# A change to a kernel

A Trainium2 kernel in raw Bass. Each change is traced through the code before it is run; then its result is given, and at the end why.

## The inputs

From the reference program:

~~~python
kernel_name = 'mk_lm_tower_d1_tok_ids512_r4_daef56'
~~~

The reference program's inputs, by name, type and shape:

~~~text
x: int32 [16, 256]
fside_BS_position: float32 [16, 256]
L0_tok_embeddings: float32 [3072, 128]
L0_tok_centers: float32 [3072]
L0_tok_log_variances: float32 [3072]
L0_attn_W_DQ: float32 [128, 64]
L0_attn_W_UQ: float32 [64, 256]
L0_attn_W_QR: float32 [64, 256]
L0_attn_W_DKV: float32 [128, 128]
L0_attn_W_UK: float32 [128, 64]
L0_attn_W_UV: float32 [128, 128]
L0_attn_W_KR: float32 [128, 64]
L0_attn_W_VR: float32 [128, 512]
L0_attn_W_O: float32 [512, 128]
L0_attn_q_ln_w: float32 [64]
L0_attn_kv_ln_w: float32 [128]
L0_attn_q_head_norm_w: float32 [64]
L0_attn_k_head_norm_w: float32 [64]
L0_ffn_w1: float32 [64, 128, 256]
L0_ffn_b1: float32 [64, 256]
L0_ffn_w2: float32 [64, 256, 128]
L0_ffn_b2: float32 [64, 128]
L0_ffn_router_w: float32 [128, 64]
L0_ffn_router_b: float32 [64]
~~~

## The kernel

This version passes the check below. Parts that the changes do not touch are left out, as marked.

~~~python
from contextlib import ExitStack
from dataclasses import dataclass
import numpy as np
import concourse.bass as bass
from concourse import mybir
F32 = mybir.dt.float32
F32R = mybir.dt.float32r
I32 = mybir.dt.int32
ACT = mybir.ActivationFunctionType
ALU = mybir.AluOpType
AX = mybir.AxisListType
P = 128
BATCH, SEQ, DIM = 16, 256, 128
TOKENS = BATCH * SEQ
# ... lines 15 to 19 left out
HEADS, KV, HD, DN, DR = 8, 2, 64, 32, 32
GROUP = HEADS // KV
LQ, LKV = 64, 128
EXPERTS, HIDDEN, ACTIVE = 64, 256, 42
DROPPED = EXPERTS - ACTIVE
# ... lines 25 to 28 left out
GT = 512
GROUPS = 4
SWEEP_TOKENS = GROUPS * GT
SWEEPS = TOKENS // SWEEP_TOKENS
WRING = 4
SPLIT_EARLY = 2
EARLY = GROUPS
NORM_PARTS = (slice(0, 16), slice(16, 24), slice(24, 32))
ROUNDS_OF_CHOICE = [(taken, op) for taken in range(0, DROPPED, 8) for op in ("max", "marks", "take")
                    if op != "marks" or DROPPED - taken < 8]
PARTS = 2
BLOCKS = 24
# ... lines 41 to 48 left out
HRING = 3
# ... lines 50 to 55 left out
LOW_AT, MIDDLE_AT, HIGH_AT = 34816, 53760, 135680
LATE_AT, TABLE_AT = 201984, 214272
def after(eng, sem, value):
    if not isinstance(value, int) or value > 0:
        eng.wait_ge(sem, value)
def hold(eng, sem, value):
    eng.wait_ge(sem, value)
    if not isinstance(value, int):
# ... lines 64 to 83 left out
def in_range(t, n):
    return not isinstance(t, int) or 0 <= t < n
def lm_tower(nc, tok, pos, emb, centers, logvar, w_dq, w_uq, w_qr, w_dkv, w_uk, w_uv, w_kr, w_vr, w_o,
# ... lines 87 to 92 left out
    with ExitStack() as whole:
# ... lines 94 to 101 left out
        rstd = keep("rstd", [P, TILES])
        ones = keep("ones", [P, P])
        with ExitStack() as attention:
# ... lines 105 to 125 left out
            mixed = part("mixed", [P, HRING, QUAD, DIM])
# ... lines 127 to 130 left out
            with ExitStack() as tower:
                flag = tower.enter_context(nc.sbuf_tensor("flag", [1, 1], I32))
                e = embed_buffers(nc, tower)
                npos = tower.enter_context(nc.sbuf_tensor("npos", [P, TILES], F32))
# ... lines 135 to 137 left out
                spent, flag_of = embed_by_block(nc, tok, pos, centers, logvar, emb, e, ident, ones, ones_row, causal,
                                                npos, wsum, rsum, source, flag, by_slot, mixed, mixed_rows, stored,
# ... lines 140 to 143 left out
            with ExitStack() as mid:
# ... lines 145 to 151 left out
                neg_max = mid.enter_context(nc.sbuf_tensor("neg_max", [P, 4, HEADS], F32))
                rowsum = mid.enter_context(nc.sbuf_tensor("rowsum", [P, 4, HEADS], F32))
# ... lines 154 to 156 left out
                tile_copied = mid.enter_context(nc.semaphore("tile_copied"))
                low = Place(nc, LOW_AT)
                middle = Place(nc, MIDDLE_AT)
                high = Place(nc, HIGH_AT)
                f = expert_buffers(nc, mid, low, high)
# ... lines 162 to 164 left out
                comb_t = middle("comb_t", [EXPERTS, TOKENS])
                gelu_out = high("gelu_out", [P, 4, HIDDEN // P, GT])
                weighed = high("weighed", [P, 2, GT])
                y_sum = high("y_sum", [P, SWEEPS, GROUPS, GT])
                loader = ExpertLoads(f, comb_t, comb_rows, w1, b1, w2, b2)
                def make_router(ps_x, ps_l, ps_c):
                    return routing(nc, mid, Place(nc, middle.at), high, ps_x, ps_l, ps_c, h, ident, ones_row,
                                   router_rev, router_b_rev, mv, rstd, x_hi, x_lo, comb_t, y_sum, f, b_t)
                last_heads = front(nc, block, mid, h, ident, ones, w, w_loaded, wsum, rsum, source, late_s, late_in,
                                   e["table"], mixed, mixed_rows, stored, rows_back, qk, v_all, rms, rms_ready, res_added, tile_copied)
# ... lines 175 to 177 left out
                route(block, router, qk_normed, y_ready, mv_copied, comb_t, comb_rows, f, loader)
                experts(nc, block, mid, middle, high, h, ident, x_hi, x_lo, f, loader, b_t, gelu_out, weighed, y_sum,
                        router, out)
def load_attention(sp, w, loaded, w_dq, w_uq, w_qr, w_dkv, w_uk, w_uv, w_kr, w_vr, w_o, q_ln, kv_ln, q_hn, k_hn,
# ... lines 182 to 195 left out
    for g in range(KV):
        heads_of = slice(g * GROUP, (g + 1) * GROUP)
        cols = slice(heads_of.start * DN, heads_of.stop * DN)
# ... lines 199 to 202 left out
        for lat in (slice(0, LQ), slice(LQ, 2 * LQ)):
            load(w["q_in"][lat, :, g, 0:DN], w_uq[:, cols].rearrange("k (j n) -> k j n", n=DN))
            load(w["q_in"][lat, :, g, DN:HD], w_qr[:, cols].rearrange("k (j n) -> k j n", n=DR))
# ... lines 206 to 227 left out
def store_mixed(sp, mixed, rows, i, stored):
    sp.dma_start(rows[slot_rows(0, i), :].rearrange("(p s) d -> p s d", p=P), mixed[:, i % HRING]
                 ).then_inc(stored[i % HRING], 16)
def embed_by_block(nc, tok, pos, centers, logvar, emb, e, ident, ones, ones_row, causal, npos, wsum, rsum, source, flag,
                   by_slot, mixed, mixed_rows, stored, scattered, late_s, late_in, load_weights):
    QUADS = TILES // QUAD
    table = e["table"]
    with ExitStack() as ctx:
        def sb(name, shape, dt=F32):
            return ctx.enter_context(nc.sbuf_tensor("b_" + name, shape, dt))
        def sem(name):
            handle = ctx.enter_context(nc.semaphore("b_" + name))
            numbers.append(handle.num)
            return handle
# ... lines 242 to 285 left out
        ps_b = ctx.enter_context(nc.psum_tensor("b_ps_b", [P, 512], F32))
# ... lines 287 to 333 left out
        def _(sp):
# ... lines 335 to 352 left out
            for i in range(LOADS_OF_HALF):
                sp.wait_ge(mixed_copied, i + 1)
                store_mixed(sp, mixed, mixed_rows[0], i, stored)
# ... lines 356 to 392 left out
        def _(act):
            act.wait_ge(blocks_in, 32)
            act.activation(block_exp[:], blocks[:, 1, :], ACT.Exp, scale=-1.0).then_inc(block_expd, 1)
            def squares(q):
# ... lines 397 to 399 left out
                for k in range(QUAD):
                    t = q * QUAD + k
                    last = act.activation(square[:, q % 2, k, :], of_tile(q, k)[:, 0:P], ACT.Square,
                                          bias=npos[:, t:t + 1])
# ... lines 404 to 412 left out
            def copy_mixed(i):
# ... lines 414 to 416 left out
                act.activation(mixed[:, i % HRING].rearrange("p s d -> p (s d)"), ps_mixed[:], ACT.Copy
# ... lines 418 to 432 left out
        def _(dve):
# ... lines 434 to 531 left out
            low, high, weakest = (over_tiles(ps_b[:, edges_at][:, k * BLOCKS:(k + 1) * BLOCKS]) for k in range(3))
            position = over_blocks(tokpos[:, 1, :])
            dve.tensor_tensor(far[:], low, position, ALU.subtract)
            link(dve.tensor_tensor(beyond[:], position, high, ALU.subtract))
# ... lines 536 to 551 left out
        def _(pe):
# ... lines 553 to 582 left out
            def mix(i):
                pe.wait_ge(copied, i + 1)
                after(pe, mixed_copied, i)
                for s in range(QUAD):
                    last = pe.matmul(ps_mixed[:, s * DIM:(s + 1) * DIM], gauss_t[:, i % 2, s * P:(s + 1) * P],
                                     table[:, i * QUAD + s, :], start=True, stop=True)
                last.then_inc(mixed_ready, 1)
            pe.wait_ge(table_in, 16)
            turn(0)
            for i in range(LOADS_OF_HALF):
# ... lines 593 to 598 left out
                mix(i)
# ... lines 600 to 602 left out
def embed_general(nc, block, signals, e, h, ident, npos, wsum_out, rsum_out, source, mixed_rows, stored, flag_of, spent):
# ... lines 604 to 606 left out
    with ExitStack() as ctx:
        def sb(name, shape, dt=F32):
            return ctx.enter_context(nc.sbuf_tensor("g_" + name, shape, dt))
        def sem(name):
            return signals.enter_context(nc.semaphore("g_" + name))
# ... lines 612 to 640 left out
        def _(act):
            def square(t, r):
                if in_range(t, TILES):
                    after(act, chosen, t - (RING - 1))
                    act.activation(z[:, r, :], cent[:], ACT.Square, bias=npos[:, bass.ds(t, 1)]).then_inc(squared, 1)
# ... lines 646 to 659 left out
            def body(act):
                act.activation(neg_prec[:], neg_prec[:], ACT.Exp, scale=-1.0).then_inc(prec_exp, 1)
# ... lines 662 to 683 left out
        def _(dve):
# ... lines 685 to 696 left out
            def step(t, r):
# ... lines 698 to 706 left out
                if not isinstance(t, int) or t >= 3:
# ... lines 708 to 744 left out
def front(nc, block, signals, h, ident, ones, w, w_loaded, wsum, rsum, source, late_s, late_in, table, mixed,
# ... lines 746 to 758 left out
    with ExitStack() as ctx:
        def sb(name, shape, dt=F32):
            return ctx.enter_context(nc.sbuf_tensor("p_" + name, shape, dt))
        def sem(name):
            return signals.enter_context(nc.semaphore("p_" + name))
# ... lines 764 to 769 left out
        rstd = sb("rstd", [P, 2, QUAD])
        shift = sb("shift", [P, 2, QUAD])
        warm = sb("warm", [P, 1])
        halves = sb("halves", [P, 2])
        xn = sb("xn", [P, QUAD, DIM])
# ... lines 775 to 804 left out
        ln_ready = sem("ln_ready")
# ... lines 806 to 855 left out
        def _(sp):
            for i in range(LOADS_OF_HALF):
                sp.wait_ge(late_copied, i + 1)
                store_mixed(sp, mixed, mixed_rows[1], i, stored)
# ... lines 860 to 871 left out
        def _(act):
# ... lines 873 to 876 left out
            def norm_x(q):
                if in_range(q, QUADS):
                    act.wait_ge(ln_ready, q + 1)
                    after(act, x_turned, q)
                    for k in range(QUAD):
                        last = act.activation(xn[:, k, :], h[:, q * QUAD + k, :], ACT.Identity,
                                              scale=rstd[:, q % 2, k:k + 1], bias=shift[:, q % 2, k:k + 1])
                    last.then_inc(x_normed, 1)
            def copy_x(q):
                if in_range(q, QUADS):
                    act.wait_ge(x_turned, q + 1)
                    act.activation(x_t[:, q % 2], ps_xkv[:], ACT.Copy).then_inc(x_copied, 1)
# ... lines 889 to 900 left out
            def copy_tile(n):
                if in_range(n, TILES):
# ... lines 903 to 910 left out
                    act.activation(qk[:, t, HEADS:NH, 0:DN], k_nope, ACT.Copy, scale=rms_of)
                    act.activation(qk[:, t, HEADS:NH, DN:HD], k_rope, ACT.Copy)
                    act.activation(v_all[:, t, :], ps_rkv[:, b, RES_COLS:RES_COLS + KV_COLS][:, V_AT], ACT.Copy,
                                   scale=rms_of).then_inc(tile_copied, 1)
# ... lines 915 to 919 left out
            def copy_late_mixed(i):
                act.wait_ge(late_mixed, i + 1)
                act.wait_ge(stored[i % HRING], 16 * (STORES_OF_HALF + i // HRING))
                act.activation(mixed[:, i % HRING].rearrange("p s d -> p (s d)"), ps_rkv[:, 1 + i % 2, :], ACT.Copy
# ... lines 924 to 926 left out
            for i in range(LOADS_OF_HALF):
# ... lines 928 to 932 left out
                if i == LOADS_OF_HALF - 1:
                    copy_x(0)
# ... lines 935 to 937 left out
            for s in range(QUADS + 1):
# ... lines 939 to 946 left out
                copy_x(s + 1)
# ... lines 948 to 952 left out
        def _(dve):
# ... lines 954 to 966 left out
            def deviations(q):
                if in_range(q, QUADS):
                    b = q % 2
                    dve.wait_ge(x_rooted, q + 1)
                    link(dve.reciprocal(rstd[:, b], x_root[:, b]))
                    dve.scalar_tensor_tensor(out=shift[:, b], in0=mean_var[:, b, :, 0], scalar=-1.0, in1=rstd[:, b],
                                             op0=ALU.mult, op1=ALU.mult).then_inc(ln_ready, 1)
# ... lines 974 to 1046 left out
        def _(pe):
# ... lines 1048 to 1070 left out
            def turn_x(q):
                if in_range(q, QUADS):
                    pe.wait_ge(x_normed, q + 1)
                    after(pe, c_copied, q)
                    for k in range(QUAD):
                        last = pe.transpose(ps_xkv[:, k * P:(k + 1) * P], xn[:, k, :], ident[:])
                    last.then_inc(x_turned, 1)
# ... lines 1078 to 1116 left out
            for i in range(LOADS_OF_HALF):
                if i + 1 < LOADS_OF_HALF:
                    turn_late(i + 1)
                else:
                    turn_x(0)
                mix_late(i)
            for s in range(QUADS + 1):
# ... lines 1124 to 1128 left out
                turn_x(s + 1)
# ... lines 1130 to 1137 left out
def attend(nc, block, signals, h, ident, causal, w_out, k_scale, qk, v_all, rms, rms_ready, res_added, tile_copied, qkn, v_s, q_t,
           k_t, neg_max, rowsum, rinv, mv, make_router, last_head_sums, last_head_roots, last_head_rms):
    UNITS = 2 * BATCH
    FIRST_EXPS = 5
    LAST = UNITS + 1
    with ExitStack() as ctx:
        def sb(name, shape, dt=F32):
            return ctx.enter_context(nc.sbuf_tensor(name, shape, dt))
        def sem(name):
            return signals.enter_context(nc.semaphore(name))
        sm = sb("sm", [P, 4, HEADS, SEQ])
        p_t = sb("p_t", [P, 2, HEADS, P])
# ... lines 1150 to 1158 left out
        router = make_router(banks_s[0:2], banks_s[2:4], banks_p)
# ... lines 1160 to 1171 left out
        p_turned = sem("p_turned")
        p_copied = sem("p_copied")
        mixed = sem("mixed")
# ... lines 1175 to 1180 left out
        def blocks_before(u, r):
            whole = u // 2 if isinstance(u, int) else (u - r % 2) // 2
# ... lines 1183 to 1192 left out
        def _(act):
            def copy_k(u, r):
                if in_range(u, UNITS):
                    q, s = r % 2, r // 2 % 2
                    act.wait_ge(k_turned, u + 1)
                    act.activation(k_t[:, s, q * P:(q + 1) * P], ps_ko[:, 0, :], ACT.Copy, scale=k_scale[:, 0:1]
                                   ).then_inc(k_copied, 1)
            def copy_p(u, r, k):
                if in_range(u, UNITS):
                    act.wait_ge(p_turned, blocks_before(u, r) + k + 1)
                    act.activation(p_t[:, k], ps_p[:], ACT.Copy).then_inc(p_copied, 1)
            def exps(u, r, heads_of):
                if in_range(u, UNITS):
# ... lines 1206 to 1208 left out
                    for n in heads_of:
                        last = act.activation(sm[:, r, n, 0:keys], sm[:, r, n, 0:keys], ACT.Exp,
                                              bias=neg_max[:, r, n:n + 1], accum_out=rowsum[:, r, n:n + 1])
# ... lines 1212 to 1217 left out
            def step(u, r):
                copy_p(u - 4, r, 0)
# ... lines 1220 to 1223 left out
                if r % 2:
                    copy_p(u - 4, r, 1)
                exps(u - 1, (r - 1) % 4, range(0, FIRST_EXPS))
                if isinstance(u, int) and u == 0:
                    last_head_roots(act)
            copy_k(0, 0)
            all_steps(act, step)
            copy_p(UNITS - 3, 1, 0)
            exps(UNITS - 1, 3, range(FIRST_EXPS, HEADS))
            copy_mv(UNITS - 8)
# ... lines 1234 to 1246 stand in the diff
        @block.gpsimd
        def _(pool):
            def norm_qk(u, r):
                if in_range(u, UNITS):
                    after(pool, q_turned, u - 1)
                    pool.tensor_tensor(qkn[:, r % 2], qk[:, u], rms[:, bass.ds(u, 1), :]
                                       .rearrange("p a n -> p (a n)").unsqueeze(2).broadcast_to([P, NH, HD]),
                                       ALU.mult).then_inc(qk_normed, 1)
            def copy_v(u, r):
                if in_range(u, UNITS):
                    q, s = r % 2, r // 2 % 2
                    after(pool, mixed, u - 2 - q)
# ... lines 1259 to 1266 left out
            def step(u, r):
# ... lines 1268 to 1270 left out
                if isinstance(u, int) and u == UNITS - 1:
                    pool.wait_ge(mv_copied, NORM_PARTS[0].stop // 4)
                    router.roots(pool, 0)
# ... lines 1274 to 1279 left out
            router.split_bias(pool)
            norm_p(UNITS - 1, 3)
            copy_v(UNITS - 1, 3)
            router.low_x(pool, 0)
            router.low_x(pool, 1)
            pool.wait_ge(mv_copied, NORM_PARTS[1].stop // 4)
            router.roots(pool, 1)
            router.norm_late(pool, 4)
            router.norm_late(pool, 5)
            router.low_x(pool, 2)
            router.weigh_early(pool, 0)
            router.low_x(pool, 3)
            pool.wait_ge(mv_copied, NORM_PARTS[2].stop // 4)
            router.roots(pool, 2)
            router.norm_late(pool, 6)
            router.norm_late(pool, 7)
        @block.vector
        def _(dve):
# ... lines 1298 to 1301 left out
            def copy_o(u):
                if in_range(u, UNITS):
                    dve.wait_ge(mixed, u + 1)
# ... lines 1305 to 1322 left out
            def maximum(u, r):
                if in_range(u, UNITS):
                    dve.wait_ge(masked, u + 1)
                    dve.tensor_reduce(neg_max[:, r, :], sm[:, r, :, 0:(r % 2 + 1) * P], AX.X, ALU.max, negate=True
                                      ).then_inc(max_ready, 1)
# ... lines 1328 to 1331 left out
            def statistics(u, slot):
                if in_range(u, UNITS):
                    hold(dve, y_added, u + 1)
                    if not isinstance(u, int) or u > 0:
# ... lines 1336 to 1341 left out
            def step(u, r):
                copy_o(u - 5)
                copy_q(u, r)
                maximum(u - 1, (r - 1) % 4)
# ... lines 1346 to 1352 left out
                    statistics(u - 5, (r - 5) % 4)
                if isinstance(u, int) and u == 0:
                    last_head_sums(dve)
                if isinstance(u, int) and u == 1:
                    last_head_rms(dve)
# ... lines 1358 to 1384 stand in the diff
            add_y(UNITS - 1)
            statistics(UNITS - 1, 3)
        @block.tensor
        def _(pe):
            def project_out(u):
# ... lines 1390 to 1395 left out
            def turn_p(u, r, k):
                if in_range(u, UNITS):
                    if k == 0:
                        pe.wait_ge(p_normed, u + 1)
                    after(pe, p_copied, blocks_before(u, r) + k)
                    for n in range(HEADS):
                        last = pe.transpose(ps_p[:, n, :], sm[:, r, n, k * P:(k + 1) * P], ident[:])
                    last.then_inc(p_turned, 1)
# ... lines 1404 to 1418 left out
            def mix(u, r):
                if in_range(u, UNITS):
                    q, s = r % 2, r // 2 % 2
                    if in_range(u + 5, UNITS):
                        pe.wait_ge(k_copied, u + 6)
                    else:
                        pe.wait_ge(o_copied, u)
                    pe.wait_ge(v_ready, u + 1)
                    for k in range(q + 1):
                        pe.wait_ge(p_copied, blocks_before(u, r) + k + 1)
                        for g in range(KV):
                            at = slice(g * HD, (g + 1) * HD)
                            last = pe.matmul(ps_ko[at, :, :].rearrange("p j q -> p (j q)"), v_s[:, s, k, at],
                                             p_t[:, k, g * GROUP:(g + 1) * GROUP, :].rearrange("p j q -> p (j q)"),
                                             start=(k == 0), stop=(k == q))
                    last.then_inc(mixed, 1)
# ... lines 1435 to 1445 left out
            def step(u, r):
                v = u - 4
                turn_p(v, r, 0)
                turn_k(u + 1, (r + 1) % 4)
                score(u, r)
                if r % 2:
                    turn_p(v, r, 1)
                project_out(u - 5)
                mix(v, r)
# ... lines 1455 to 1459 left out
            all_steps(pe, step)
            turn_p(UNITS - 3, 1, 0)
            project_out(UNITS - 4)
            pe.wait_ge(masked, UNITS)
            router.turn_x(pe, 0)
# ... lines 1465 to 1477 stand in the diff
            mix(UNITS - 1, 3)
            project_out(UNITS - 1)
        return router, qk_normed, y_ready, mv_copied
class Place:
    def __init__(self, nc, at):
# ... lines 1483 to 1487 left out
        handle = self.nc.alloc_sbuf_tensor_at(name, shape, dt, offset=self.at)
        self.at = self.at + (size + 31) // 32 * 32
        return handle
@dataclass
class Routing:
# ... lines 1493 to 1498 stand in the diff
    first_exps: object
    second_exps: object
# ... lines 1501 to 1506 stand in the diff
    choose_rounds: object
    choose_round: object
    choose_end: object
    copy_b1: object
    turn_x: object
    logit: object
    turn_b1: object
    turn_comb: object
    hi_ready: object
    x_used: object
    exp_one: object
    b1_copied: object
    comb_copied: object
def routing(nc, signals, sb, lasting, ps_x, ps_l, ps_c, h, ident, ones_row, router_rev, router_b_rev, mv, rstd, x_hi,
            x_lo, comb_t, y_sum, f, b_t):
    QT = GT // P
# ... lines 1523 to 1529 stand in the diff
    rb = sb("rb", [1, EXPERTS])
    rb_hi = sb("rb_hi", [1, EXPERTS], F32R)
    rb_lo = sb("rb_lo", [1, EXPERTS], F32R)
    ones_r = sb("ones_r", [1, P], F32R)
    xn = sb("r_xn", [P, XN, QT, DIM])
    x_s = sb("x_s", [P, 2, GT])
    neg_max = sb("r_neg_max", [P, 2, QT])
    e1 = sb("e1", [P, 2, QT, EXPERTS])
    s1 = sb("s1", [P, 2, QT])
    r1 = sb("r1", [P, QT])
    neg_p_early = sb("neg_p", [P, 2, QT, EXPERTS])
    e2_early = sb("e2", [P, 2, QT, EXPERTS])
    comb = lasting("comb", [P, 2, QT, EXPERTS])
    left = lasting("left", [P, QT, EXPERTS])
    low = lasting("low", [P, QT, 8])
    top = lasting("top", [P, 2, QT, EXPERTS])
    s2 = lasting("s2", [P, QT])
    r2 = lasting("r2", [P, 2, QT])
    power = lasting("r_power", [P, TILES])
    var_eps = lasting("r_var_eps", [P, TILES])
    neg_mean = lasting("r_neg_mean", [P, TILES])
    shift = lasting("r_shift", [P, TILES])
    half_group = QT * EXPERTS
    loads = sem("r_loads")
    bias_step = sem("r_bias_step")
    bias_ready = sem("r_bias_ready")
# ... lines 1556 to 1561 stand in the diff
    hi_ready = sem("hi_ready")
    x_used = sem("x_used")
    logits = sem("logits")
    max_ready = sem("r_max_ready")
    exp_one = sem("exp_one")
    p_step = sem("p_step")
# ... lines 1568 to 1572 left out
    comb_turned = sem("comb_turned")
    comb_copied = sem("comb_copied")
    b1_turned = sem("b1_turned")
    b1_copied = sem("b1_copied")
    def cols(q):
        return slice(q * GT, (q + 1) * GT)
    def kept(early, group, q):
        if q < EARLY:
            return early[:, q % 2]
        at = slice((q - EARLY) % 2 * half_group, ((q - EARLY) % 2 + 1) * half_group)
        return y_sum[:, SWEEPS - 1, group + (q - EARLY) // 2, at].rearrange("p (k e) -> p k e", k=QT)
# ... lines 1584 to 1587 left out
    def spread(of_tile):
        return of_tile.unsqueeze(2).broadcast_to([P, QT, EXPERTS])
    def load_router(sp):
        sp.dma_start(rw[:], router_rev).then_inc(loads, 16)
        sp.dma_start(rb[:], router_b_rev.rearrange("(a n) -> a n", a=1)).then_inc(loads, 16)
    def split_bias(pool):
# ... lines 1594 to 1598 left out
    def roots(pool, part):
        at = NORM_PARTS[part]
        pool.memset(power[:, at], -0.5)
        pool.tensor_scalar(neg_mean[:, at], mv[:, at, 0], -1.0, None, ALU.mult)
        pool.tensor_scalar(var_eps[:, at], mv[:, at, 1], LN_EPS, None, ALU.add).then_inc(root_step, 1)
        pool.wait_ge(root_step, 2 * part + 1)
# ... lines 1605 to 1617 stand in the diff
        pool.wait_ge(turned, q - XN + 1)
        for k in range(QT):
            t = q * QT + k
            last = pool.tensor_scalar(xn[:, q % XN, k, :], h[:, t, :], rstd[:, t:t + 1], shift[:, t:t + 1], ALU.mult,
                                      ALU.add)
        last.then_inc(normed_late, 1)
    def copy_x(act, q):
        if in_range(q, QUADS):
            b = q % 2
            act.wait_ge(turned, q + 1)
            after(act, x_used, q - 1)
            act.activation(x_s[:, b], ps_x[b], ACT.Copy).then_inc(x_copied, 1)
            act.activation(x_hi[:, cols(q)], ps_x[b], ACT.Copy).then_inc(hi_ready, 1)
    def first_exps(act, q):
        if in_range(q, QUADS):
            b = q % 2
            act.wait_ge(max_ready, q + 1)
            for k in range(QT):
                last = act.activation(e1[:, b, k, :], ps_l[b][:, k * EXPERTS:(k + 1) * EXPERTS], ACT.Exp,
                                      bias=neg_max[:, b, k:k + 1], accum_out=s1[:, b, k:k + 1])
            last.then_inc(exp_one, 1)
    def second_exps(act, q):
        if in_range(q, QUADS):
            act.wait_ge(p_ready, q + 1)
            act.activation(e2(q), neg_p(q), ACT.Exp, scale=-1.0).then_inc(exp_two, 1)
    def weigh_early(pool, q):
        b = q % 2
        pool.wait_ge(r2_ready, q + 1)
        after(pool, comb_turned, q - 1)
        pool.tensor_tensor(comb[:, b], top[:, b], spread(r2[:, b]), ALU.mult).then_inc(comb_ready, 1)
    def weigh(act, q):
        if in_range(q, QUADS):
            b = q % 2
            act.wait_ge(r2_ready, q + 1)
            after(act, comb_turned, q - 1)
            for k in range(QT):
                last = act.activation(comb[:, b, k, :], top[:, b, k, :], ACT.Copy, scale=r2[:, b, k:k + 1])
            last.then_inc(comb_ready, 1)
    def copy_comb(act, q):
# ... lines 1657 to 1662 stand in the diff
                           ).then_inc(x_used, 1)
    def maximum(dve, q):
        if in_range(q, QUADS):
            b = q % 2
            dve.wait_ge(logits, q + 1)
            dve.tensor_reduce(neg_max[:, b], ps_l[b][:, 0:QT * EXPERTS].rearrange("p (k e) -> p k e", k=QT),
                              AX.X, ALU.max, negate=True).then_inc(max_ready, 1)
    def probabilities(dve, q):
        if in_range(q, QUADS):
            b = q % 2
            dve.wait_ge(exp_one, q + 1)
            dve.reciprocal(r1[:], s1[:, b]).then_inc(p_step, 1)
            dve.wait_ge(p_step, q + 1)
            dve.scalar_tensor_tensor(out=neg_p(q), in0=e1[:, b], scalar=-1.0, in1=spread(r1[:]), op0=ALU.mult,
                                     op1=ALU.mult).then_inc(p_ready, 1)
    def choose_round(dve, q, n):
        taken, op = ROUNDS_OF_CHOICE[n]
        before = q * (2 * len(ROUNDS_OF_CHOICE) + 2)
# ... lines 1681 to 1684 left out
        for half, tiles in enumerate((range(0, QT // 2), range(QT // 2, QT))):
# ... lines 1686 to 1695 left out
    def choose_end(dve, q):
        b, rounds = q % 2, len(ROUNDS_OF_CHOICE)
        before = q * (2 * rounds + 2)
        dve.wait_ge(top_step, before + 2 * rounds)
        dve.wait_ge(exp_two, q + 1)
        dve.scalar_tensor_tensor(out=top[:, b], in0=left[:], scalar=MARK, in1=e2(q), op0=ALU.is_gt,
                                 op1=ALU.mult).then_inc(top_step, 1)
        dve.wait_ge(top_step, before + 2 * rounds + 1)
        dve.tensor_reduce(s2[:], top[:, b], AX.X, ALU.add).then_inc(top_step, 1)
        dve.wait_ge(top_step, before + 2 * rounds + 2)
        dve.reciprocal(r2[:, b], s2[:]).then_inc(r2_ready, 1)
    def choose_rounds(dve, q, first, stop):
        for n in range(first, stop):
            choose_round(dve, q, n)
    def copy_b1(dve):
        dve.wait_ge(b1_turned, 1)
        dve.tensor_copy(b_t[:], ps_c[1][:, 0:(HC + 1) * EXPERTS].rearrange("p (c e) -> p c e", c=HC + 1)
                        ).then_inc(b1_copied, 1)
    def turn_x(pe, q):
# ... lines 1715 to 1722 stand in the diff
            last.then_inc(turned, 1)
    def logit(pe, q):
        if in_range(q, QUADS):
            b = q % 2
            pe.wait_ge(bias_ready, 1)
            after(pe, exp_one, q - 1)
            for n, part in enumerate((rb_hi, rb_lo)):
                pe.matmul(ps_l[b][:, 0:QT * EXPERTS], ones_r[:],
                          part[:].unsqueeze(1).broadcast_to([1, QT, EXPERTS]), start=(n == 0), stop=False)
            pe.wait_ge(x_copied, q + 1)
            for k in range(QT):
                last = pe.matmul(ps_l[b][:, k * EXPERTS:(k + 1) * EXPERTS], x_s[:, b, k * P:(k + 1) * P], rw[:],
                                 start=False, stop=(k == QT - 1))
            last.then_inc(logits, 1)
    def turn_b1(pe):
        pe.wait_ge(f["b1_in"], 16)
        pe.wait_ge(f["b2_in"], 16)
        for c in range(HC):
            pe.transpose(ps_c[1][:, c * EXPERTS:(c + 1) * EXPERTS], f["b1_rows"][:, c * P:(c + 1) * P],
                         ident[0:EXPERTS, 0:EXPERTS])
        last = pe.transpose(ps_c[1][:, HC * EXPERTS:(HC + 1) * EXPERTS], f["b2_rows"][:], ident[0:EXPERTS, 0:EXPERTS])
        last.then_inc(b1_turned, 1)
    def turn_comb(pe, q):
        if in_range(q, QUADS):
            after(pe, comb_copied, q - 1)
            pe.wait_ge(comb_ready, q + 1)
# ... lines 1749 to 1756 stand in the diff
    @block.sync
    def _(sp):
        sp.wait_ge(qk_normed, TILES)
        router.load_router(sp)
        loader.biases(sp)
        sp.wait_ge(y_ready, TILES)
        for r in range(WRING):
            loader.weights(sp, r, r)
        for q in range(EARLY):
            loader.write_rows(sp, router, q)
            sp.wait_ge(f["rows_out"], 16 * (q + 1))
            for r in range(WRING):
                loader.first_row(sp, r, q)
# ... lines 1770 to 1789 stand in the diff
        router.second_exps(act, 7)
    @block.gpsimd
    def _(pool):
        def early_weights(r):
            round_weights(pool, f, r, r, 32)
            rest_of_weights(pool, f, r, f["hi_copied"], r + 1)
        early_weights(0)
        router.weigh_early(pool, 1)
        router.low_x(pool, 4)
        early_weights(1)
        router.low_x(pool, 5)
        router.weigh_early(pool, 2)
        router.low_x(pool, 6)
        router.low_x(pool, 7)
        router.weigh_early(pool, 3)
# ... lines 1805 to 1848 stand in the diff
    return {
        "w_raw": low("w_raw", [P, WRING, 2, HIDDEN]),
        "w_hi": low("w_hi", [P, WRING, 2, HIDDEN], F32R),
        "w_lo": high("w_lo", [P, WRING, 2, HIDDEN], F32R),
        "c_row": high("c_row", [P, WRING, SWEEP_TOKENS]),
# ... lines 1854 to 1865 left out
class ExpertLoads:
    def __init__(self, f, comb_t, comb_rows, w1, b1, w2, b2):
        self.f, self.comb_t, self.comb_rows, self.w1, self.b1, self.w2, self.b2 = f, comb_t, comb_rows, w1, b1, w2, b2
# ... lines 1869 to 1876 left out
    def write_rows(self, sp, router, q):
        at = slice(q * GT, (q + 1) * GT)
        sp.wait_ge(router.comb_copied, q + 1)
        sp.dma_start(self.comb_rows[:, at], self.comb_t[:, at]).then_inc(self.f["rows_out"], 16)
# ... lines 1881 to 1894 left out
def experts(nc, block, signals, middle, high, h, ident, x_hi, x_lo, f, loader, b_t, gelu_out, weighed, y_sum, router,
            out):
    LAG = 4
    RING = LAG
    GELUS = 4
    YS = 2
    STEPS = GROUPS * EXPERTS
    BODY = GROUPS * WRING
    ROUNDS = EXPERTS // WRING
    BODIES = STEPS // BODY
# ... lines 1905 to 1907 left out
    with ExitStack() as ctx:
        def sem(name):
            return signals.enter_context(nc.semaphore(name))
# ... lines 1911 to 1913 left out
        warm = high("f_warm", [P, 1])
# ... lines 1915 to 1919 left out
        hi_ready = sem("g_hi_ready")
# ... lines 1921 to 1927 left out
        QUADS_OF_ROUTE = TOKENS // GT
        LATE_CHOICES = QUADS_OF_ROUTE - EARLY
        WOVEN = 2 * LATE_CHOICES + 2
        y_tokens = out.rearrange("b s d -> (b s) d").rearrange("(w t p) d -> w p t d", w=SWEEPS, p=P)
        def quad_of(i):
            return EARLY + (i - 3) // 2 if isinstance(i, int) and i % 2 and 3 <= i < WOVEN else None
        def bodies(eng, w, step):
            if w == 0:
                for i in range(1, WOVEN):
                    for r in range(BODY):
                        step(i, r)
            with eng.Fori(1 if w else WOVEN, BODIES if w < SWEEPS - 1 else BODIES - 1) as i:
                for r in range(BODY):
                    step(i, r)
            if w == SWEEPS - 1:
                for r in range(BODY):
                    step(BODIES - 1, r)
        @block.sync
        def _(sp):
# ... lines 1947 to 1957 left out
            for i in range(1, WOVEN + 1):
                for r in range(WRING):
                    load(0, i * WRING + r, r)
                if i >= 4 and i % 2 == 0:
                    loader.write_rows(sp, router, EARLY + (i - 4) // 2)
            with sp.Fori(WOVEN + 1, ROUNDS) as i:
# ... lines 1964 to 1966 left out
            for w in range(1, SWEEPS):
                with sp.Fori(0, ROUNDS) as i:
# ... lines 1969 to 1974 left out
        def _(pool):
            def add(w, s, r):
                g = r % GROUPS
                pool.wait_ge(weigh_done, w * STEPS + s + 1)
                if not isinstance(s, int) or s >= 2 * GROUPS:
# ... lines 1980 to 1982 left out
            def rest(E, r):
                if in_range(E, SWEEPS * EXPERTS):
                    rest_of_weights(pool, f, r, f["hi_rounded"], E - (SPLIT_EARLY - 1))
            def step(w, i, r):
                if r % GROUPS == 2:
                    rest(w * EXPERTS + i * WRING + r // GROUPS + 3, (r // GROUPS + 3) % WRING)
                add(w, i * BODY + r, r)
            rest(SPLIT_EARLY, SPLIT_EARLY)
            for w in range(SWEEPS):
                for r in range(BODY):
                    if r >= GROUPS:
                        step(w, 0, r)
                    elif r == 2:
                        rest(w * EXPERTS + 3, 3)
                with pool.Fori(1, BODIES if w < SWEEPS - 1 else BODIES - 1) as i:
                    for r in range(BODY):
                        step(w, i, r)
            for r in range(BODY):
                step(SWEEPS - 1, BODIES - 1, r)
        @block.scalar
        def _(act):
            def gelu(S, e, r):
                if not isinstance(S, int) or S >= GELUS:
                    act.wait_ge(lo_ready, S - (GELUS - 1))
                hold(act, hidden, S + 1)
                for c in range(HC):
                    last = act.activation(gelu_out[:, r % GELUS, c, :], ps_h[:, r % 2, c, :], ACT.Gelu,
                                          bias=b_t[:, c, bass.ds(e, 1)])
                last.then_inc(gelu_done, 1)
            def high(S, r):
                if not isinstance(S, int) or S >= 0:
                    act.wait_ge(gelu_done, S + 1)
                    if not isinstance(S, int) or S >= RING:
                        act.wait_ge(summed, S - (RING - 1))
                    act.activation(g_hi[:, r % RING], gelu_out[:, r % GELUS], ACT.Copy).then_inc(hi_ready, 1)
            def round_ahead(E, r, loaded):
                if in_range(E, SWEEPS * EXPERTS):
                    act.wait_ge(f["w_in"][r], loaded)
                    if not isinstance(E, int) or E >= WRING:
                        act.wait_ge(summed, (E - (WRING - 1)) * GROUPS)
                    act.activation(f["w_hi"][:, r], f["w_raw"][:, r], ACT.Copy).then_inc(f["hi_rounded"], 1)
            def step(w, i, r):
                S, e = w * STEPS + i * BODY + r, i * WRING + r // GROUPS
# ... lines 2026 to 2038 stand in the diff
            act.wait_ge(router.b1_copied, 1)
            for w in range(SWEEPS):
                for r in range(BODY):
                    step(w, 0, r)
                bodies(act, w, lambda i, r: step(w, i, r))
            high(SWEEPS * STEPS - 1, BODY - 1)
        @block.vector
        def _(dve):
            def weigh(w, i, r):
                s, g, k = i * BODY + r, r % GROUPS, r // GROUPS
                S = w * STEPS + s
                if w == 0 and isinstance(i, int) and i == 0:
                    if k == 0:
                        dve.wait_ge(f["first_in"][g], 16 * WRING)
                elif g == 0:
                    dve.wait_ge(row_in[k], (w * ROUNDS + i) * 16)
                if isinstance(s, int) and s < GROUPS:
                    to = y_sum[:, w, g, :]
                else:
                    to = weighed[:, r % 2, :]
                    if not isinstance(s, int) or s >= GROUPS + 2:
                        dve.wait_ge(added, w * ADDS + s - (GROUPS + 1))
                    elif w:
                        dve.wait_ge(added, w * ADDS)
                dve.wait_ge(summed, S + 1)
# ... lines 2064 to 2067 left out
            def low(S, r):
                if not isinstance(S, int) or 0 <= S < SWEEPS * STEPS:
                    dve.wait_ge(hi_ready, S + 1)
# ... lines 2071 to 2077 left out
            def step(w, i, r):
                weigh(w, i, r)
                low(w * STEPS + i * BODY + r + 2, (r + 2) % BODY)
                if w == 0 and isinstance(i, int) and 1 <= i < WOVEN - 1 and r % GROUPS == 1:
                    q, n = EARLY + (i - 1) // 2, (i - 1) % 2 * WRING + r // GROUPS
                    if n < len(ROUNDS_OF_CHOICE):
                        router.choose_round(dve, q, n)
                    else:
                        router.choose_end(dve, q)
# ... lines 2087 to 2089 left out
            for w in range(SWEEPS):
                for r in range(BODY):
# ... lines 2092 to 2098 left out
        def _(pe):
            def tokens(w, g):
                return slice(w * SWEEP_TOKENS + g * GT, w * SWEEP_TOKENS + (g + 1) * GT)
            def first(S, e, w, r, reuse):
# ... lines 2103 to 2105 left out
                if reuse:
                    pe.wait_ge(gelu_done, S - 1)
# ... lines 2108 to 2114 left out
            def second(S, r, reuse):
                k, slot, to = r // GROUPS, r % RING, ps_y[:, r % YS, :]
                pe.wait_ge(lo_ready, S + 1)
                if reuse:
                    pe.wait_ge(weigh_done, S - (YS - 1))
# ... lines 2120 to 2125 left out
            def pair(w, i, r):
                at = w * STEPS + i * BODY
                second(at + (r - LAG), (r - LAG) % BODY, True)
                first(at + r, w * EXPERTS + i * WRING + r // GROUPS, w, r, True)
            def turn_y(w, g):
                n = w * GROUPS + g
                if n < 2:
                    pe.wait_ge(router.comb_copied, QUADS_OF_ROUTE)
                else:
                    pe.wait_ge(y_added, n - 1)
                pe.wait_ge(added, (w + 1) * ADDS - (GROUPS - 1) + g)
# ... lines 2137 to 2152 stand in the diff
                if w == 0:
                    for i in range(1, WOVEN):
                        for r in range(BODY):
                            pair(w, i, r)
                            if quad_of(i) and r == 6:
                                router.turn_comb(pe, quad_of(i))
                with pe.Fori(1 if w else WOVEN, BODIES) as i:
                    for r in range(BODY):
                        pair(w, i, r)
            for r in range(LAG):
                second(SWEEPS * STEPS - LAG + r, BODY - LAG + r, True)
# ... lines 2164 to 2201 left out
~~~

## The check

Each version is built for the chip and then run in the instruction-level simulator with its race detector on. The run must end, and the outputs must be finite and agree with the reference within bounds. A version can fail by a data race, a semaphore race, a deadlock, NaN or inf, wrong values, a read of memory that it has not written, or a refusal by the build. The simulator fills memory that was never written with NaN and refuses most reads of bytes that still belong to an earlier tile.

## Change 1, to the kernel above

~~~diff
--- before.py
+++ after.py
@@ -1234,13 +1234,16 @@
             copy_p(UNITS - 3, 1, 1)
             router.copy_x(act, 0)
             router.copy_x(act, 1)
+            router.norm(act, 2)
             copy_p(UNITS - 2, 2, 0)
             router.first_exps(act, 0)
+            act.wait_ge(mixed, UNITS - 1)
+            copy_p(UNITS - 1, 3, 0)
+            router.norm(act, 3)
             router.copy_x(act, 2)
-            copy_p(UNITS - 1, 3, 0)
-            router.second_exps(act, 0)
             router.first_exps(act, 1)
             copy_p(UNITS - 1, 3, 1)
+            router.second_exps(act, 0)
             router.copy_x(act, 3)
             router.second_exps(act, 1)
             copy_mv(UNITS - 4)
@@ -1358,27 +1361,25 @@
             all_steps(dve, step)
             copy_o(UNITS - 4)
             statistics(UNITS - 5, 3)
-            router.norm(dve, 0)
-            router.norm(dve, 1)
+            router.norm_early(dve, 0)
+            router.norm_early(dve, 1)
             invert(UNITS - 1, 3)
             add_y(UNITS - 4)
             statistics(UNITS - 4, 0)
-            router.norm(dve, 2)
-            router.norm(dve, 3)
             copy_o(UNITS - 3)
             router.maximum(dve, 0)
             add_y(UNITS - 3)
             statistics(UNITS - 3, 1)
             router.probabilities(dve, 0)
-            router.choose_rounds(dve, 0, 0, 2)
+            router.choose_rounds(dve, 0, 0, 1)
+            router.maximum(dve, 1)
             copy_o(UNITS - 2)
-            router.choose_rounds(dve, 0, 2, 4)
-            router.maximum(dve, 1)
-            router.choose_rounds(dve, 0, 4, 5)
-            router.probabilities(dve, 1)
+            router.choose_rounds(dve, 0, 1, 3)
             add_y(UNITS - 2)
             statistics(UNITS - 2, 2)
-            router.choose_rounds(dve, 0, 5, len(ROUNDS_OF_CHOICE))
+            router.choose_rounds(dve, 0, 3, 4)
+            router.probabilities(dve, 1)
+            router.choose_rounds(dve, 0, 4, len(ROUNDS_OF_CHOICE))
             router.choose_end(dve, 0)
             copy_o(UNITS - 1)
             router.choose_rounds(dve, 1, 0, 2)
@@ -1465,13 +1466,13 @@
             turn_p(UNITS - 3, 1, 1)
             router.turn_x(pe, 1)
             mix(UNITS - 3, 1)
+            turn_p(UNITS - 2, 2, 0)
             router.logit(pe, 0)
-            turn_p(UNITS - 2, 2, 0)
             project_out(UNITS - 3)
+            router.logit(pe, 1)
+            turn_p(UNITS - 1, 3, 0)
+            mix(UNITS - 2, 2)
             router.turn_x(pe, 2)
-            mix(UNITS - 2, 2)
-            turn_p(UNITS - 1, 3, 0)
-            router.logit(pe, 1)
             turn_p(UNITS - 1, 3, 1)
             project_out(UNITS - 2)
             router.turn_x(pe, 3)
@@ -1493,6 +1494,7 @@
     load_router: object
     split_bias: object
     roots: object
+    norm_early: object
     norm: object
     norm_late: object
     copy_x: object
@@ -1501,6 +1503,7 @@
     weigh_early: object
     weigh: object
     copy_comb: object
+    copy_comb_early: object
     low_x: object
     maximum: object
     probabilities: object
@@ -1523,7 +1526,8 @@
     QUADS = TILES // QT
     HC = HIDDEN // P
     XN = 4
-    ON_VECTOR = 4
+    ON_VECTOR = 2
+    ON_SCALAR = 2
     def sem(name):
         return signals.enter_context(nc.semaphore(name))
     rw = sb("rw", [P, EXPERTS])
@@ -1556,6 +1560,7 @@
     root_step = sem("r_root_step")
     ln_ready = sem("r_ln_ready")
     normed = sem("r_normed")
+    normed_scalar = sem("r_normed_scalar")
     normed_late = sem("r_normed_late")
     turned = sem("r_turned")
     x_copied = sem("r_x_copied")
@@ -1605,13 +1610,20 @@
         pool.tensor_tensor(rstd[:, at], var_eps[:, at], power[:, at], ALU.pow).then_inc(root_step, 1)
         pool.wait_ge(root_step, 2 * part + 2)
         pool.tensor_tensor(shift[:, at], neg_mean[:, at], rstd[:, at], ALU.mult).then_inc(ln_ready, 1)
-    def norm(dve, q):
+    def norm_early(dve, q):
         dve.wait_ge(ln_ready, 1)
         for k in range(QT):
             t = q * QT + k
             last = dve.tensor_scalar(xn[:, q % XN, k, :], h[:, t, :], rstd[:, t:t + 1], shift[:, t:t + 1], ALU.mult,
                                      ALU.add)
         last.then_inc(normed, 1)
+    def norm(act, q):
+        act.wait_ge(ln_ready, 1)
+        for k in range(QT):
+            t = q * QT + k
+            last = act.activation(xn[:, q % XN, k, :], h[:, t, :], ACT.Identity, scale=rstd[:, t:t + 1],
+                                  bias=shift[:, t:t + 1])
+        last.then_inc(normed_scalar, 1)
     def norm_late(pool, q):
         part = next(n for n, at in enumerate(NORM_PARTS) if at.start <= q * QT < at.stop)
         pool.wait_ge(ln_ready, part + 1)
@@ -1657,6 +1669,9 @@
         if in_range(q, QUADS):
             act.wait_ge(comb_turned, q + 1)
             act.activation(comb_t[:, cols(q)], ps_c[q % 2][0:EXPERTS], ACT.Copy).then_inc(comb_copied, 1)
+    def copy_comb_early(dve, q):
+        dve.wait_ge(comb_turned, q + 1)
+        dve.tensor_copy(comb_t[:, cols(q)], ps_c[q % 2][0:EXPERTS]).then_inc(comb_copied, 1)
     def low_x(pool, q):
         pool.wait_ge(hi_ready, q + 1)
         pool.tensor_tensor(x_lo[:, cols(q)], x_s[:, q % 2], x_hi[:, cols(q)].bitcast(F32), ALU.subtract
@@ -1715,8 +1730,10 @@
         if in_range(q, QUADS):
             if q < ON_VECTOR:
                 pe.wait_ge(normed, q + 1)
+            elif q < ON_VECTOR + ON_SCALAR:
+                pe.wait_ge(normed_scalar, q - ON_VECTOR + 1)
             else:
-                pe.wait_ge(normed_late, q - ON_VECTOR + 1)
+                pe.wait_ge(normed_late, q - (ON_VECTOR + ON_SCALAR) + 1)
             after(pe, hi_ready, q - 1)
             for k in range(QT):
                 last = pe.transpose(ps_x[q % 2][:, k * P:(k + 1) * P], xn[:, q % XN, k, :], ident[:])
@@ -1749,8 +1766,8 @@
             for k in range(QT):
                 last = pe.transpose(ps_c[q % 2][0:EXPERTS, k * P:(k + 1) * P], comb[:, q % 2, k, :], ident[:])
             last.then_inc(comb_turned, 1)
-    return Routing(load_router, split_bias, roots, norm, norm_late, copy_x, first_exps, second_exps, weigh_early, weigh,
-                   copy_comb, low_x, maximum, probabilities, choose_rounds, choose_round, choose_end, copy_b1, turn_x,
+    return Routing(load_router, split_bias, roots, norm_early, norm, norm_late, copy_x, first_exps, second_exps,
+                   weigh_early, weigh, copy_comb, copy_comb_early, low_x, maximum, probabilities, choose_rounds, choose_round, choose_end, copy_b1, turn_x,
                    logit, turn_b1, turn_comb, hi_ready, x_used, exp_one, b1_copied, comb_copied)
 def route(block, router, qk_normed, y_ready, mv_copied, comb_t, comb_rows, f, loader):
     ROUNDS = len(ROUNDS_OF_CHOICE)
@@ -1770,20 +1787,19 @@
     @block.scalar
     def _(act):
         router.first_exps(act, 2)
+        router.copy_x(act, 4)
         router.second_exps(act, 2)
-        router.copy_x(act, 4)
         router.first_exps(act, 3)
-        router.copy_comb(act, 0)
         router.copy_x(act, 5)
         router.second_exps(act, 3)
+        router.copy_comb(act, 0)
         router.first_exps(act, 4)
-        router.copy_comb(act, 1)
         router.copy_x(act, 6)
         router.second_exps(act, 4)
         router.first_exps(act, 5)
         router.copy_x(act, 7)
+        router.copy_comb(act, 1)
         router.second_exps(act, 5)
-        router.copy_comb(act, 2)
         router.first_exps(act, 6)
         router.second_exps(act, 6)
         router.first_exps(act, 7)
@@ -1805,44 +1821,47 @@
     @block.vector
     def _(dve):
         router.maximum(dve, 2)
+        router.choose_rounds(dve, 1, 2, 4)
         router.probabilities(dve, 2)
-        router.choose_rounds(dve, 1, 2, 4)
         router.maximum(dve, 3)
         router.choose_rounds(dve, 1, 4, ROUNDS)
         router.choose_end(dve, 1)
         router.probabilities(dve, 3)
         router.copy_b1(dve)
-        router.choose_rounds(dve, 2, 0, 4)
+        router.choose_rounds(dve, 2, 0, 2)
         router.maximum(dve, 4)
-        router.choose_rounds(dve, 2, 4, ROUNDS)
-        router.choose_end(dve, 2)
+        router.choose_rounds(dve, 2, 2, 4)
         router.probabilities(dve, 4)
         router.maximum(dve, 5)
-        router.choose_rounds(dve, 3, 0, 4)
+        router.choose_rounds(dve, 2, 4, ROUNDS)
         router.probabilities(dve, 5)
+        router.choose_end(dve, 2)
         router.maximum(dve, 6)
-        router.choose_rounds(dve, 3, 4, ROUNDS)
-        router.choose_end(dve, 3)
+        router.choose_rounds(dve, 3, 0, 1)
         router.probabilities(dve, 6)
         router.maximum(dve, 7)
+        router.choose_rounds(dve, 3, 1, 3)
         router.probabilities(dve, 7)
+        router.copy_comb_early(dve, 2)
+        router.choose_rounds(dve, 3, 3, ROUNDS)
+        router.choose_end(dve, 3)
     @block.tensor
     def _(pe):
         router.logit(pe, 2)
         router.turn_b1(pe)
         router.turn_x(pe, 4)
         router.logit(pe, 3)
+        router.turn_x(pe, 5)
         router.turn_comb(pe, 0)
-        router.turn_x(pe, 5)
         router.logit(pe, 4)
+        router.turn_x(pe, 6)
         pe.wait_ge(router.b1_copied, 1)
-        router.turn_comb(pe, 1)
-        router.turn_x(pe, 6)
         router.logit(pe, 5)
         router.turn_x(pe, 7)
+        router.turn_comb(pe, 1)
         router.logit(pe, 6)
+        router.logit(pe, 7)
         router.turn_comb(pe, 2)
-        router.logit(pe, 7)
 def expert_buffers(nc, ctx, low, high):
     def sem(name):
         return ctx.enter_context(nc.semaphore(name))
@@ -2026,13 +2045,18 @@
                 gelu(S, e, r)
                 if w == 0 and quad_of(i) and r == 2:
                     router.weigh(act, quad_of(i))
-                if r % GROUPS == 1:
+                if r % GROUPS == 1 and not (isinstance(S, int) and S < LAG):
                     ahead = r // GROUPS + SPLIT_EARLY
                     round_ahead(w * EXPERTS + i * WRING + ahead, ahead % WRING,
                                 (w * ROUNDS + i + ahead // WRING) * 32 + 32)
-                high(S - 1, (r - 1) % BODY)
-                if isinstance(S, int) and S == 1:
+                if isinstance(S, int) and S < LAG:
+                    high(S, r)
+                elif not isinstance(S, int) or S > LAG:
+                    high(S - 1, (r - 1) % BODY)
+                if isinstance(S, int) and S == LAG - 2:
                     router.copy_comb(act, EARLY - 1)
+                if isinstance(S, int) and S == LAG:
+                    round_ahead(SPLIT_EARLY, SPLIT_EARLY, 32)
                 if w == 0 and quad_of(i) and r == 8:
                     router.copy_comb(act, quad_of(i))
             act.activation(warm[:], ident[:, 0:1], ACT.Gelu)
@@ -2137,16 +2161,17 @@
                 for t in range(GTILES):
                     last = pe.transpose(ps_t[:, g % 2, t * P:(t + 1) * P], y_sum[:, w, g, t * P:(t + 1) * P], ident[:])
                 last.then_inc(y_turned, 1)
-            pe.wait_ge(router.hi_ready, QUADS_OF_ROUTE)
-            pe.wait_ge(router.x_used, QUADS_OF_ROUTE)
-            pe.wait_ge(router.exp_one, QUADS_OF_ROUTE)
             for w in range(SWEEPS):
                 start = w * STEPS
                 for r in range(BODY):
+                    if w == 0 and r < 2:
+                        pe.wait_ge(router.x_used, (EARLY, QUADS_OF_ROUTE)[r])
+                    if w == 0 and r == LAG:
+                        pe.wait_ge(router.exp_one, QUADS_OF_ROUTE)
                     if w or r >= LAG:
                         second(start + r - LAG, (r - LAG) % BODY, w > 0 or r - LAG >= YS)
                     first(start + r, w * EXPERTS + r // GROUPS, w, r, w > 0 or r >= 2)
-                    if w == 0 and r == 1:
+                    if w == 0 and r == 2:
                         router.turn_comb(pe, EARLY - 1)
                     if w and GROUPS - 1 <= r < 2 * GROUPS - 1:
                         turn_y(w - 1, r - (GROUPS - 1))
~~~

### Trace

1. Hunks in order.
- ACT tail of `attend`: adds `router.norm(act, 2)`, `norm(act, 3)` and `act.wait_ge(mixed, UNITS - 1)`; reorders `copy_p`, `copy_x`, exps.
- DVE tail: `norm_early` for quads 0 and 1; rounds of quad 0 re-cut.
- PE tail: `turn_p(31,0)` moves before `mix(30)`, `logit(1)` moves earlier.
- `Routing`: two new fields, `ON_SCALAR = 2`, semaphore `normed_scalar`, `copy_comb_early` on DVE, three-way wait in `turn_x`.
- `route`: new orders on ACT, DVE, PE; comb quad 2 is copied by DVE.
- Experts ACT: `high` same-step for S<4, `round_ahead(2)` at S=4, comb quad 3 at S=2.
- Experts PE: three entry waits become `x_used` 4 and 8, then `exp_one` 8 at r=4; `hi_ready` wait removed; `turn_comb(3)` at r=2.

2. Does `copy_p(31,3,0)` overwrite `p_t[:,0]` under `mix(30)`? The transposes of unit 31 now precede `mix(30)` on PE, so `p_turned` no longer proves that read finished. The new `act.wait_ge(mixed, 31)` does: `mix(30)` is the 31st increment. `copy_p(30,2,0)` is covered because `turn_p(30)` follows `mix(29)` on PE. `p_t[:,1]` of unit 31 was last read by `mix(29)`.

3. Can that wait hang? Blocks before unit 30 are 45 and before unit 31 are 46. `mix(30)` needs `p_copied` 46, copied before the wait, and `o_copied` 30. `copy_o(29)` needs `mix(29)` only. `turn_p(31,0)` needs `p_normed` 32, from pool after DVE `invert(31)`, which follows `norm_early` 0 and 1; those need `ln_ready` 1 from `roots(0)`. ACT `first_exps(0)` needs `maximum(0)`, which needs `logit(0)` and `x_copied` 1. `logit(1)` needs `x_copied` 2, already on ACT before the wait. No cycle here.

4. Next on the tail: DVE `maximum(1)` needs `logit(1)`; `copy_o(30)` needs `mixed` 31; `add_y(30)` needs `project_out(30)`, which follows `turn_p(31,1)`, needing `p_copied` 47 from ACT. ACT did that copy before `norm(3)`. `turn_x(2)` needs `normed_scalar` 1 and `hi_ready` 1. `second_exps(0)` precedes `copy_x(3)` and serves `choose_end(0)`. `copy_x(3)` needs `x_used` 2, from pool `low_x(1)`. All progress.

5. Norm counts: `normed` 1,2 for q=0,1; `normed_scalar` 1,2 for q=2,3; `normed_late` is q-3 for q=4..7. `norm` computes rstd*h+shift by Identity with per-partition scale and bias, the ScalarE form func(scale*in+bias), from SBUF. `ln_ready` 1 orders `rstd` and `shift`. `norm_late(6)` reuses `xn[2]` after `turned` 3.

6. Is `x_s` overwritten before its logit? `copy_x(q)` waits `turned` q+1, so it is enough that `turn_x(q)` follows `logit(q-2)` on PE. Order: logit 0,1, x2, x3, logit 2, x4, logit 3, x5, logit 4, x6, logit 5, x7, logit 6, 7. Every pair holds. Pool's read is held by `after(act, x_used, q - 1)`.

7. `e1[b]` is held if `probabilities(q-2)` comes before `maximum(q)` on DVE: P0,M1,P1,M2,P2,M3,P3,M4,P4,M5,P5,M6,P6,M7,P7 holds. `neg_p` early slots: P2 follows `choose_end(0)`, P3 follows `choose_end(1)`. `ROUNDS_OF_CHOICE` has 2+2+3=7 entries; q0 runs 0-1,1-3,3-4,4-7; q1 0-2,2-4,4-7; q2 0-2,2-4,4-7; q3 0-1,1-3,3-7. None lost, and no two quads share `left` at once.

8. `comb_copied` is now incremented by two engines. Could DVE's quad 2 copy beat ACT's quad 1 copy and let `write_rows(1)` through? `turn_comb(2)` only waits `comb_copied` 1, so it does not prevent this. DVE, however, ran `probabilities(7)` first, which waits `exp_one` 8; ACT `first_exps(7)` follows `copy_comb(1)`, and the ScalarE queue is strict FIFO per the Trainium skill's PSUM page. For quad 3, ACT waits `comb_turned` 4, which needs `comb_ready` 4, `r2_ready` 4 and `choose_end(3)`, placed after DVE's copy. The sequence 1,2,3,4 is fixed.

9. `ps_c` banks: `turn_comb(2)` writes `ps_c[0]` after copy 0; `turn_comb(3)` writes `ps_c[1]` after copy 1. `turn_comb(1)` follows `pe.wait_ge(router.b1_copied, 1)`. The DVE copy goes PSUM to fp32 SBUF, which is legal.

10. `route` progress: `turn_comb(0)` needs `weigh_early(0)`, in the earlier pool block. `copy_comb(1)` needs `turn_comb(1)`, fed by `weigh_early(1)` before `low_x(4)`. `turn_comb(2)` needs `choose_end(2)`, after P5, needing logit 5 and `copy_x(5)`. `logit(7)` needs `copy_x(7)`, needing `x_used` 6 from `low_x(5)`, ahead of `weigh_early(2)` on pool. DVE then waits `comb_turned` 3. No cycle.

11. Experts entry: `first(0..3)` read tokens of quads 0-3, so `x_used` 4 covers `x_hi` and `x_lo`. `first(0)` may run while ACT reads `ps_x[1]` for quad 7. The bank assignment of `ps_h` is left out. The staged waits (8 before slot 1, `exp_one` before `ps_y`) fit slot 0 off the `ps_x` banks, but printed lines do not close it.

12. Are `high(0..2)` safe on SBUF? Router's `sb` starts at `middle.at`, and experts also allocate from `middle`. `choose_end(3)` now follows P7, so `exp_one` 8 no longer covers its read of `e2_early[1]`. Offsets: constants to 1536, `xn` to 9728, `x_s` to 13824, `e1` from 13856, `neg_p` 15968, `e2` 18016 to 20064. If `g_hi` comes first in `middle`, slots of 4096 bytes put slot 0 on constants and dead `xn`, slot 1 on `xn`, slot 2 on `x_s[0]` after `x_used` 8, slot 3 on `e1`. `high(3)` follows `copy_comb(3)`, hence `choose_end(3)`. `low(0)` is on DVE after `choose_end(3)`. The allocation lines are left out.

13. `high` coverage: S=0..3 give 0..3, S=4 none, S=5 gives 4, and the tail gives the last one. `gelu(4)` needs `lo_ready` 1; `high(4)` needs `summed` 1 from `second(0)` at r=4. `round_ahead(2,2,32)` at S=4 equals the skipped call and precedes expert 3 at S=5. ACT at S=2 waits for `turn_comb(3)`, which PE issues after `first(2)`, whose `gelu_done` 1 is already given. No hang.

14. Every printed place closes. The riskiest accesses are `first(0)` after only `x_used` 4 and `high(0)` beside DVE's late choice; both rest on unseen placement. The risky `p_t` rewrite is closed by `act.wait_ge(mixed, UNITS - 1)`. The forecast is a pass, with a data race as the remaining risk.

Verdict before the run: it passes the check (chance of passing: 77 in 100).

### Result

The version passed the check. It also gave the right result on a Trainium2 chip.

## Why change 1 passed

A near version failed with a data race:

~~~text
RaceCondition: Single-core race (core 0)
WRITE(p_t) without proper synchronization with prior op READ(p_t) which is PE instruction #1365, but this WRITE is only synchronized with PE instructions through #1364.
Prior Instruction I-5069 :  PE Matmult wait:S[p_copied]>=46 out=[dt.float32@ps_ko_set:[[512, 64], [1, 512]]] in=[dt.float32@p_t_set:[[2048, 128], [1, 512]], dt.float32@v_s_set+256:[[512, 128], [1, 64]]] start_tensor_calc=True stop_tensor_calc=True tile_size=(128, 64) tile_position=(0, 0) 
[cut]
~~~

From that version to this one:

~~~diff
--- before.py
+++ after.py
@@ -1238,4 +1238,5 @@
             copy_p(UNITS - 2, 2, 0)
             router.first_exps(act, 0)
+            act.wait_ge(mixed, UNITS - 1)
             copy_p(UNITS - 1, 3, 0)
             router.norm(act, 3)
~~~

The weakest place is `p_t[:, 0]` at the end of `attend`. The change puts `turn_p(UNITS - 1, 3, 0)` ahead of `mix(UNITS - 2, 2)` on PE. Before it, the transposes of unit 31 followed the reads of unit 30, so the `p_turned` wait inside `copy_p` also proved those reads complete. Now it proves only the transposes. The added `act.wait_ge(mixed, UNITS - 1)` restores the order: `mixed` reaches 31 on the last matmul of `mix(30)`.

The near version lacks just that line. Its message names a PE matmul reading `p_t` after `wait:S[p_copied]>=46`. Blocks before unit 30 are 45, so 46 is the k = 0 wait of `mix(30)`. The read is #1365 and the write is synchronized only through #1364, likely the last transpose of `turn_p(31,0)`. The write is likely `copy_p(UNITS - 1, 3, 0)`, as the message does not print it.

The rule comes from the message and the code: a semaphore raised by a PE matmul or transpose covers PE work up to that instruction, not the matmul after it. The wait did not hang in the run. `mix(30)` needs the 46th copy, which ACT issues earlier, `v_ready` 31 from pool, and `copy_o(29)`, whose printed wait is for `mix(29)`. The PE work that the change queued ahead of it, `logit(1)` and `turn_p(31,0)`, does not need the copy behind the wait either.

The trace in hindsight. The forecast was right. Step 2 decided it, naming the lost cover of `p_turned` and the wait that replaces it; step 3 argued against the hang. Their counts recompute (31 in step 2, 45 and 46 in step 3). Step 3 leaves out the `v_ready` 31 wait of `mix(30)`, and its "`copy_o(29)` needs `mix(29)` only" is too strong: part of `copy_o` is left out, and `copy_o(29)` also stands behind `norm_early`, `invert(31)` and `add_y(28)` in the DVE order. Step 12 is false in "slot 2 on `x_s[0]`" and "slot 3 on `e1`": on its own assumed placement, slot 2 spans 8192 to 12288, so it also takes the `xn` tail to 9728 and 512 bytes of `x_s[1]`; slot 3, to 16384, takes the rest of `x_s[1]`, `neg_max`, `e1`, `s1`, `r1` and the start of `neg_p`. Steps 11 and 12 rested on left-out placement of `ps_h` and `g_hi`. The pass settles their race doubts for the checker; the chip run shows only a right result.

To carry over. When a PE transpose is moved ahead of a matmul that reads the buffer its copy will overwrite, check that the copying engine is ordered after that matmul, for example by a wait on a semaphore raised by it or by a later PE matmul or transpose, and that the matmul can finish without that copy.
